# A change to a kernel

A Trainium2 kernel in raw Bass. Each change is traced through the code before it is run; then its result is given, and at the end why.

## The inputs

From the reference program:

~~~python
kernel_name = 'mk_sandwich_d1_jaxref_r4_72d827'
_drawn_inputs = setup_inputs
def setup_inputs(seed: int=0):
    np.random.seed(seed)
    _w = jnp.asarray
    def _L0_attn_setup():
        import jax, jax.numpy as jnp
        import numpy as np
        D_MODEL = 256
        NUM_HEADS = 16
        D_H = D_MODEL // NUM_HEADS
        BATCH, SEQ = (4, 512)
        key = jax.random.key(seed)
        kx, kq, kk, kv, ko = jax.random.split(key, 5)
        sigma = (2.0 / (D_MODEL + D_MODEL)) ** 0.5
        def trunc(k):
            return jax.random.truncated_normal(k, -3.0, 3.0, (D_MODEL, D_MODEL), dtype=jnp.float32) * sigma
        return {'x': jax.random.normal(kx, (BATCH, SEQ, D_MODEL), dtype=jnp.float32), 'Wq': trunc(kq), 'Wk': trunc(kk), 'Wv': trunc(kv), 'Wo': trunc(ko)}
    _L0_attn_in = _L0_attn_setup()
    def _L0_ffn_setup():
        import jax, jax.numpy as jnp
        import numpy as np
        ALPHA = 1.702
        LIMIT = 7.0
        TOP_K = 2
        key = jax.random.key(seed)
        ks = jax.random.split(key, 4)
        B, S, H, E, I = (2, 256, 256, 8, 512)
        return {'hidden_states': jax.random.normal(ks[0], (B, S, H), jnp.float32), 'router_weight': jax.random.normal(ks[1], (E, H), jnp.float32), 'router_bias': jnp.zeros((E,), jnp.float32), 'gate_up_proj': jax.random.normal(ks[2], (E, H, 2 * I), jnp.float32) * 0.02, 'gate_up_bias': jnp.zeros((E, 2 * I), jnp.float32), 'down_proj': jax.random.normal(ks[3], (E, I, H), jnp.float32) * 0.02, 'down_bias': jnp.zeros((E, H), jnp.float32)}
    _L0_ffn_in = _L0_ffn_setup()
    _d = {'L0_attn_x': _L0_attn_in['x'], 'L0_attn_Wq': _L0_attn_in['Wq'], 'L0_attn_Wk': _L0_attn_in['Wk'], 'L0_attn_Wv': _L0_attn_in['Wv'], 'L0_attn_Wo': _L0_attn_in['Wo'], 'L0_ffn_router_weight': _L0_ffn_in['router_weight'], 'L0_ffn_router_bias': _L0_ffn_in['router_bias'], 'L0_ffn_gate_up_proj': _L0_ffn_in['gate_up_proj'], 'L0_ffn_gate_up_bias': _L0_ffn_in['gate_up_bias'], 'L0_ffn_down_proj': _L0_ffn_in['down_proj'], 'L0_ffn_down_bias': _L0_ffn_in['down_bias']}
    _x0 = _d['L0_attn_x']
    _d['L0_attn_x'] = jax.random.normal(jax.random.fold_in(jax.random.key(seed), 1), (8, 1024, 256), dtype=_x0.dtype)
    del _x0
    return _d
def setup_inputs(seed=0):
    import zlib
    import numpy as np
    out = dict(_drawn_inputs(seed))
    spreads = {'L0_ffn_router_bias': (0.0, 0.486),
     'L0_ffn_gate_up_bias': (0.0, 0.1),
     'L0_ffn_down_bias': (0.0, 0.1)}
    factors = {}
    for name, (base, spread) in spreads.items():
        noise = np.random.default_rng([zlib.crc32(name.encode()), seed]).standard_normal(out[name].shape)
        drawn = base * np.exp(spread * noise) if base else spread * noise
        out[name] = jnp.asarray(drawn.astype(out[name].dtype))
    for name, factor in factors.items():
        out[name] = (out[name] * factor).astype(out[name].dtype)
    return out
~~~

## The kernel

This version passes the check below. Parts that the changes do not touch are left out, as marked.

~~~python
from contextlib import ExitStack
import concourse.bass as bass
from concourse import mybir
ALU = mybir.AluOpType
ACT = mybir.ActivationFunctionType
AX = mybir.AxisListType
F32 = mybir.dt.float32
BF16 = mybir.dt.bfloat16
I32 = mybir.dt.int32
U32 = mybir.dt.uint32
P = 128
QUAD = 32
B, S, D = 8, 1024, 256
T = B * S
H, DH = 16, 16
KT = D // P
HALF = 512
NB = HALF // P
SB = S // P
PARTS = 3
E, I = 8, 512
TOPK = 2
KI = I // P
EPS = 1e-5
# ... lines 25 to 29 left out
ROW = D + 5
REGION = T + P
TILES = T * TOPK // P + E
DUMMY = E * REGION
SPARE = 12
ENTRIES = TILES + 4
# ... lines 36 to 48 left out
def first_stage(nc, x, wq_t, wk_t, wv_t, qk_parts, v_aug, consts):
    STORES = 4 * PARTS + 1
    STEPS = 2 * B
    ident = consts["ident"]
    with ExitStack() as ctx:
        def sb(name, shape, dt=F32):
            return ctx.enter_context(nc.sbuf_tensor(name, shape, dt))
        def sem(name):
            return ctx.enter_context(nc.semaphore(name))
        w_qk = sb("w_qk", [P, KT, 2 * D])
        w_v = sb("w_v", [P, KT, D])
        xin = sb("xin", [P, 2, NB, D])
        xn = sb("xn", [P, 2, NB, D])
        stats = sb("a_stats", [P, NB, 6])
        pad = sb("a_pad", [P, 1])
        mv = sb("a_mv", [P, NB, 2])
        var = sb("a_var", [P, NB])
        rstd = sb("a_rstd", [P, NB])
# ... lines 67 to 73 left out
        weights_in = sem("weights_in")
        x_in = [sem(f"x_in{u}") for u in range(2)]
        stats_ready, mv_ready, var_ready, rstd_ready = (sem("a_" + n) for n in ("stats", "mv", "var", "rstd"))
# ... lines 77 to 79 left out
        out_done = [sem(f"a_out{u}") for u in range(2)]
# ... lines 81 to 85 left out
        def _(sp):
# ... lines 87 to 91 left out
            def store(b, u):
                sp.wait_ge(part3, b * 8 + 4 * u + 4 + 2)
                for z in range(PARTS):
                    for m in range(4):
                        sp.dma_start(qk_t[b, u, z, m // 2, m % 2], parts[:, u, z, m]).then_inc(out_done[u], 16)
                sp.wait_ge(v_ready, b * 2 + u + 2)
                sp.dma_start(v_t[b, u], vout[:, u].rearrange("p h c d -> p h (c d)")).then_inc(out_done[u], 16)
# ... lines 99 to 141 left out
        def _(act):
# ... lines 143 to 158 left out
            def values(n, u):
                act.wait_ge(v_ps, n + 1)
                act.activation(vout[:, u, :, :, 0:DH], ps_v[:].rearrange("p c (h d) -> p h c d", d=DH),
                               ACT.Copy).then_inc(v_ready, 1)
# ... lines 163 to 175 left out
        def _(pool):
            def root(n):
                pool.wait_ge(mv_ready, n + 1)
                pool.tensor_tensor(var[:], mv[:, :, 1], consts["eps"], ALU.add).then_inc(var_ready, 1)
                pool.wait_ge(var_ready, n + 1)
                pool.tensor_tensor(rstd[:], var[:], consts["power"], ALU.pow).then_inc(rstd_ready, 1)
            def third(n, u):
                for m in range(4):
                    pool.wait_ge(part2, n * 4 + m + 1)
                    pool.tensor_tensor(parts[:, u, 2, m], rest[:, m % 2], parts[:, u, 1, m],
                                       ALU.subtract).then_inc(part3, 1)
            pool.sem_inc(part3, 2)
# ... lines 188 to 196 left out
        def _(pe):
# ... lines 198 to 219 left out
            pe.wait_ge(weights_in, 48)
# ... lines 221 to 223 left out
            with pe.Fori(0, B - 1) as b:
                for u in range(2):
                    n = b * 2 + 1 + u
                    q_and_k(n, 1 - u)
                    turn_over(n + 1, u)
# ... lines 229 to 235 stand in the diff
    EXPC = [(j, q0 := max(j * P, bank * HALF), (bank + 1) * HALF - q0)
            for bank in range(2) for j in range(SB) if j * P < (bank + 1) * HALF]
    NM, NE = len(MAXC), len(EXPC)
    RS, RE, RP, RJ = 3, 3, 16, 4
    HIGH_AT = 7
# ... lines 241 to 245 left out
    with ExitStack() as ctx:
        def sb(name, shape, dt=F32):
            return ctx.enter_context(nc.sbuf_tensor(name, shape, dt))
        def sem(name):
            return ctx.enter_context(nc.semaphore(name))
# ... lines 251 to 253 left out
        cmax = sb("cmax", [P, 2, NM])
        rmax = sb("rmax", [P, 2, SB])
        mpart = sb("mpart", [P, 2, SB], BF16)
        mrow = sb("mrow", [2 * SB, P], BF16)
        pw = sb("pw", [P, RP, HALF])
# ... lines 259 to 264 stand in the diff
        loads = [sem(f"loads{s}") for s in range(SETS * 4)]
        rows_in = [sem(f"rows_in{s}") for s in range(SETS * 4)]
        ones, carried = sem("b_ones"), sem("b_carried")
        s_scores, s_cmax = sem("s_scores"), sem("s_cmax")
        s_rmax, s_mhi, s_mlo = sem("s_rmax"), sem("s_mhi"), sem("s_mlo")
# ... lines 270 to 275 stand in the diff
        first_bank = sum(q0 < HALF for j, q0, w in EXPC)
        first_out, second_out = 11, 5
        def head(i, u, d):
            far = u * 4 + d
            return far % (SETS * 4), i + far // (SETS * 4)
        block = ctx.enter_context(nc.Block())
        @block.sync
        def _(sp):
            def load(n, slot):
                at = 0
                for z, often in ((0, 3), (1, 2), (2, 1)):
                    rows = slice(at, at + often * DH)
                    sp.dma_start(qs[rows, slot], qk_parts[n, 0, z:z + 1].broadcast_to([often, DH, S])).then_inc(loads[slot], 16)
                    sp.dma_start(ks[rows, slot], qk_parts[n, 1, 0:often]).then_inc(loads[slot], 16)
                    at += often * DH
                sp.dma_start(vs[:, slot], v_aug[n]).then_inc(loads[slot], 16)
            def turn(i, u, refill=True):
# ... lines 293 to 295 left out
                sp.dma_start(o_t[quad], ot[:]).then_inc(o_out, 16)
                if refill:
                    for d in range(4):
                        load((quad + SETS) * 4 + d, u * 4 + d)
            for n in range(SETS * 4):
                load(n, n)
            with sp.Fori(0, LOOP - 1) as i:
                for u in range(SETS):
                    turn(i, u)
# ... lines 305 to 310 stand in the diff
                pool.wait_ge(rows_sb, n + 1)
# ... lines 312 to 317 stand in the diff
            pool.wait_ge(ones, 1)
            def low(n, par):
                pool.wait_ge(s_mhi, n + 1)
                pool.tensor_tensor(mpart[:, 1], rmax[:, par], mpart[:, 0], ALU.subtract).then_inc(s_mlo, 1)
            def cut(quad, k):
# ... lines 323 to 351 left out
        def _(dve):
            for k in range(2):
                dve.sem_inc(o_copied[k], 1)
            dve.sem_inc(o_out, 16)
            def maxima(h, par, rows=True, left=None, then=None):
                for c, (i, k0, w) in enumerate(MAXC):
# ... lines 358 to 364 left out
                    if k0 + w == (i + 1) * P:
# ... lines 366 to 368 left out
                        dve.tensor_tensor_reduce(summed[:, n % RJ, 0:w], ps_s[:, c % RS, 0:w], after[:, HALF - w:HALF], 1.0, LOWEST,
                                                 ALU.add, ALU.max, dst).then_inc(s_cmax, 1)
# ... lines 371 to 376 left out
            def second_bank_out(quad):
                dve.wait_ge(pv_done, (quad + 1) * NE + RP // 4)
                dve.tensor_copy(ot[:, HALF:S], ps_o[:, HALF:S]).then_inc(o_copied[1], 1)
            def turn(i, u, heads=4, first=False):
# ... lines 381 to 386 left out
                def first_bank_out(c=first_out):
                    if c == first_out:
                        dve.wait_ge(pv_done, quad * NE + first_bank + RP // 4)
                        dve.wait_ge(o_out, quad * 16 + 16)
                        dve.tensor_copy(ot[:, 0:HALF], ps_o[:, 0:HALF]).then_inc(o_copied[0], 1)
# ... lines 392 to 397 left out
                if 0 < heads < 4:
                    dve.wait_ge(rows_ps, HEADS)
                    slot, times = head(i, u, AHEAD + heads - 2)
                    dve.wait_ge(rows_in[slot], (times + 1) * 16)
                    dve.tensor_copy(mrow[:], rows_tile).then_inc(rows_sb, 1)
            for h in range(AHEAD):
                maxima(h, h % 2, rows=(h > 0), left=(rows_in[h - 2], 16) if h >= 2 else None)
# ... lines 405 to 407 left out
                    turn(i, u)
            for quad in range((LOOP - 1) * SETS + 1, QUADS):
                turn(quad // SETS, quad % SETS, heads=max(0, min(4, HEADS - quad * 4 - AHEAD)))
            second_bank_out(QUADS - 1)
        @block.scalar
# ... lines 413 to 418 stand in the diff
            def turn(i, u, heads=4):
                quad = i * SETS + u
                for c, (j, q0, w) in enumerate(EXPC):
                    act.wait_ge(pv_done, quad * NE + c + 1)
                    for s in range(4):
# ... lines 424 to 429 left out
                        act.activation(pw[:, g % RP, 0:w], ps_e[:, g % RE, 0:w], ACT.Exp, scale=SCALE).then_inc(e_done, 1)
            for h in range(AHEAD - 1):
                if h > 0:
                    act.wait_ge(rows_ps, h)
                high(h, h % 2)
            for turns in (range(0, E), range(E, LOOP)):
# ... lines 436 to 441 stand in the diff
                turn(quad // SETS, quad % SETS, heads=max(0, min(4, HEADS - quad * 4 - AHEAD)))
        @block.tensor
        def _(pe):
            pe.sem_inc(pv_done, RP // 4)
            def max_scores(h, slot, c, first=False):
# ... lines 447 to 453 left out
                if c == TURN_AT and not first:
                    pe.wait_ge(s_mlo, h)
                    pe.wait_ge(s_cmax, h * NM + TURN_AT + 2 - RS)
                    pe.transpose(rows_tile, mpart[:].rearrange("p z i -> p (z i)"), ident_b).then_inc(rows_ps, 1)
# ... lines 458 to 463 left out
            def weigh(quad, u, c):
# ... lines 465 to 467 left out
                if c in DIAGONAL:
                    pe.wait_ge(cut_done, quad * ND + DIAGONAL.index(c) + 1)
# ... lines 470 to 475 left out
            def turn(i, u, heads=4, more=True, first=False):
                quad = i * SETS + u
                for c in range(NE):
                    for s in range(4):
# ... lines 480 to 485 left out
                        elif d == heads and m == TURN_AT and 0 < heads < 4:
                            pe.wait_ge(s_mlo, HEADS)
                            pe.transpose(rows_tile, mpart[:].rearrange("p z i -> p (z i)"), ident_b).then_inc(rows_ps, 1)
                        if c + 1 < NE:
                            exp_scores(quad, u * 4 + s, c + 1, s)
                        elif more:
                            slot, times = head(i, u, 4 + s)
                            pe.wait_ge(rows_in[slot], (times + 1) * 16)
# ... lines 494 to 503 left out
            for s in range(4):
                pe.wait_ge(rows_in[s], 16)
# ... lines 506 to 513 left out
class Marks:
    def __init__(self, sem, start):
        self.sem, self.start, self.n = sem, start, 0
    def on(self, instruction):
        instruction.then_inc(self.sem, 1)
        self.n += 1
    def wait(self, engine):
        engine.wait_ge(self.sem, self.start + self.n)
def output_stage(nc, x, o_t, rden, wo_t, router_t, router_bias, x1, xs, consts, kept, biases_of, biases, biases_in):
    STEPS = 2 * B
    CHAIN_A, CHAIN_B = 2, 14
    FIRST = 5
    base, table, expert_f = kept
    b_gu, b_dn = biases
    iota_e = consts["iota_e"]
    with ExitStack() as ctx:
        def sb(name, shape, dt=F32):
            return ctx.enter_context(nc.sbuf_tensor(name, shape, dt))
        def sem(name):
            return ctx.enter_context(nc.semaphore(name))
# ... lines 534 to 539 left out
        on = sb("on", [P, KT, HALF])
        xin = sb("c_xin", [P, 2, NB, D])
        minus = sb("c_minus", [P, NB])
        y = sb("c_y", [P, NB, D])
        x1_sb = sb("x1_sb", [P, 2, NB, D])
        h = sb("c_h", [P, 2, NB, ROW])
        h_t = sb("h_t", [P, KT, HALF])
        stats = sb("c_stats", [P, 2, NB, 6])
        mv = sb("c_mv", [P, 2, NB, 2])
        var = sb("c_var", [P, 2, NB])
        rstd = sb("c_rstd", [P, 2, NB])
        pad = sb("c_pad", [P, 16])
# ... lines 552 to 565 left out
        zeros = sb("zeros", [P, NB, ROW])
# ... lines 567 to 580 left out
        weights_in, rd_ready = sem("c_weights_in"), sem("c_rd_ready")
# ... lines 582 to 585 left out
        on_ready, w_ps, mv_ready, var_ready, rstd_ready, x1_ready, h_ready, h_free = (sem("c_" + n) for n in (
# ... lines 587 to 598 left out
        x1_v = x1.rearrange("(b u c p) d -> b u p c d", b=B, u=2, p=P)
# ... lines 600 to 603 left out
        def _(sp):
            for k in range(2):
                sp.dma_start(den[:, k * HALF:(k + 1) * HALF], den_v[:, k * HALF:(k + 1) * HALF]).then_inc(den_in[k], 16)
            sp.dma_start(w_o[:], wo_t.rearrange("(k p) n -> p k n", p=P)).then_inc(weights_in, 16)
            sp.dma_start(w_r[:], router_t.rearrange("(k p) n -> p k n", p=P)).then_inc(weights_in, 16)
            sp.dma_start(bias_r[:], router_bias.rearrange("(a e) -> a e", a=1).broadcast_to([P, E])).then_inc(weights_in, 16)
            def load(b, u):
                for t in range(KT):
                    sp.dma_start(o_in[:, u, t], o_v[b, u, t, 0]).then_inc(loads[u], 16)
            def load_rden(b, u):
                for t in range(KT):
                    sp.dma_start(rd_in[:, u, t], rd_v[b, u, t].unsqueeze(1).broadcast_to([H // KT, DH, HALF])).then_inc(loads[u], 16)
            def load_x(b, u):
                sp.dma_start(xin[:, u], x_v[b, u]).then_inc(x_loads[u], 16)
            def store(b, u):
                sp.wait_ge(x1_ready, b * 2 + u + 1)
                sp.dma_start(x1_v[b, u], x1_sb[:, u]).then_inc(stored[u], 16)
# ... lines 621 to 623 left out
            for u in range(2):
                sp.wait_ge(rd_ready, u + 1)
                sp.dma_start(rden[:, u * HALF:(u + 1) * HALF], den[:, u * HALF:(u + 1) * HALF]).then_inc(rd_out[u], 16)
# ... lines 627 to 630 left out
            sp.dma_start(b_gu[:].rearrange("p e m -> p (e m)"), biases_of[0]).then_inc(biases_in, 16)
            sp.dma_start(b_dn[:].rearrange("p e d -> p (e d)"),
                         biases_of[1].rearrange("(a e) d -> a (e d)", a=1).broadcast_to([P, E * D])).then_inc(biases_in, 16)
# ... lines 634 to 642 left out
            for k in range(SPARE // NB):
                sp.dma_start(xs[DUMMY + k * NB * P:DUMMY + (k + 1) * NB * P, :].rearrange("(c p) d -> p c d", p=P),
                             zeros[:]).then_inc(zeros_out, 16)
            sp.wait_ge(zero_at_ready, 1)
            for u in range(2):
                sp.wait_ge(scattered[u], B * NB * TOPK * 16)
            for e in range(E):
                row = sp.value_load(zero_at[0:1, e:e + 1], min_val=0, max_val=E * REGION - P)
                sp.dma_start(xs[bass.ds(row, P), :], zeros[:, 0]).then_inc(zeros_out, 16)
            for u in range(2):
                sp.wait_ge(stored[u], (B + 1) * 16)
            sp.wait_ge(zeros_out, (E + SPARE // NB) * 16)
        @block.vector
        def _(dve):
            dve.memset(sel[:, NB], 0.0)
            for e in range(E):
                last = dve.memset(base[:, e:e + 1], float(e * REGION))
            last.then_inc(base_set, 1)
            dve.memset(zeros[:], 0.0).then_inc(zeroed, 1)
            for u in range(2):
                dve.sem_inc(stored[u], 16)
            for k in range(2):
                dve.wait_ge(den_in[k], 16)
                dve.reciprocal(den[:, k * HALF:(k + 1) * HALF], den[:, k * HALF:(k + 1) * HALF]).then_inc(rd_ready, 1)
# ... lines 667 to 673 stand in the diff
                dve.wait_ge(loads[u], (b + 1) * 4 * 16)
                dve.tensor_tensor(on[:], o_in[:, u], rd_in[:, u], ALU.mult).then_inc(on_ready, 1)
            def moments(mark, src, k):
                for c in range(NB):
                    last = dve.bn_stats(stats[:, k, c], src(c))
                mark.on(last)
                mark.wait(dve)
                dve.memset(pad[:, k:k + 1], 0.0)
                for c in range(NB):
                    last = dve.bn_aggr(mv[:, k, c], stats[:, k, c])
                last.then_inc(mv_ready, 1)
            def choose(n, mark):
                dve.wait_ge(r_ps, n + 1)
                mark.on(dve.tensor_tensor(logits[:], ps_rv, bias_r[:].unsqueeze(1).broadcast_to([P, NB, E]), ALU.add))
                mark.wait(dve)
# ... lines 689 to 692 left out
                mark.wait(dve)
                dve.tensor_tensor(diff[:], top[:], top[:, :, 0:1].broadcast_to([P, NB, E]), ALU.subtract).then_inc(ex_in, 1)
# ... lines 695 to 697 left out
                mark.wait(dve)
                mark.on(dve.tensor_copy(at_f[:], top_at[:, :, 0:TOPK]))
                mark.wait(dve)
                for k in range(TOPK):
                    last = dve.tensor_tensor(hot[:, :, k], iota_e.unsqueeze(1).broadcast_to([P, NB, E]),
                                             at_f[:, :, k:k + 1].broadcast_to([P, NB, E]), ALU.is_equal)
                mark.on(last)
                mark.wait(dve)
                dve.tensor_tensor(sel[:, 0:NB], hot[:, :, 0], hot[:, :, 1], ALU.add).then_inc(sel_ready, 1)
            def place(n, u, mark):
                dve.wait_ge(ex_ready, n + 1)
                mark.on(dve.reduce_sum(total[:], ex[:], AX.X))
                mark.wait(dve)
                mark.on(dve.reciprocal(rtotal[:], total[:]))
                mark.wait(dve)
# ... lines 713 to 719 stand in the diff
                mark.on(dve.tensor_tensor(base, base, ps_k[:, NB * E:(NB + 1) * E], ALU.add))
                for k in range(TOPK):
                    last = dve.tensor_tensor(prod[:, :, k], hot[:, :, k], pos[:], ALU.mult)
                mark.on(last)
                mark.wait(dve)
                mark.on(dve.reduce_sum(slot_f[:].rearrange("p c k -> p (c k)"), prod[:].rearrange("p c k e -> p (c k) e"), AX.X))
                mark.wait(dve)
                dve.tensor_copy(slot_i[:, u], slot_f[:].rearrange("p c k -> p (c k)")).then_inc(slots_ready, 1)
            def turn(n, u, ahead=None, before=True):
                a, r = Marks(chain_a, n * CHAIN_A), Marks(chain_b, (n - 1) * CHAIN_B)
                dve.wait_ge(w_ps, n + 1)
                moments(a, lambda c: ps_w[:, u, c], 0)
                dve.wait_ge(mv_ready, n * 2 + 1)
                dve.tensor_scalar(minus[:], mv[:, 0, :, 0], -1.0, None, ALU.mult).then_inc(minus_ready, 1)
# ... lines 734 to 736 left out
                dve.wait_ge(rstd_ready, n * 2 + 1)
# ... lines 738 to 749 left out
                dve.wait_ge(rstd_ready, n * 2 + 2)
# ... lines 751 to 763 left out
            dve.wait_ge(chain_b, STEPS * CHAIN_B)
# ... lines 765 to 767 left out
            mark.wait(dve)
            mark.on(dve.tensor_tensor(above[:], count[:].unsqueeze(2).broadcast_to([P, E, T // P]),
                                      consts["tile_at"][:, 0:T // P].unsqueeze(1).broadcast_to([P, E, T // P]), ALU.is_gt))
            mark.wait(dve)
            mark.on(dve.reduce_sum(n_tiles[:], above[:], AX.X))
            mark.wait(dve)
# ... lines 774 to 776 left out
            mark.wait(dve)
            mark.on(dve.reduce_sum(ends[:], upto[:], AX.X))
            mark.wait(dve)
            mark.on(dve.tensor_tensor(past[:], ends[:].unsqueeze(1).broadcast_to([P, ENTRIES, E]),
                                      consts["tile"].unsqueeze(2).broadcast_to([P, ENTRIES, E]), ALU.is_le))
            mark.wait(dve)
            mark.on(dve.tensor_tensor(moved[:], past[:], step[:].unsqueeze(1).broadcast_to([P, ENTRIES, E]), ALU.mult))
            mark.on(dve.reduce_sum(entry[:, 1], past[:], AX.X))
            mark.wait(dve)
# ... lines 786 to 812 left out
        def _(pool):
            def root(n, k):
# ... lines 815 to 817 left out
                pool.tensor_tensor(rstd[:, k], var[:, k], consts["power"], ALU.pow).then_inc(rstd_ready, 1)
            def scatter(n, u, half):
                if half == 0:
                    pool.wait_ge(slots_ready, n + 1)
                    pool.tensor_tensor(pad[:, 4 + u:5 + u], consts["row"], consts["row"], ALU.add)
                for k in (range(FIRST), range(FIRST, NB * TOPK))[half]:
                    pool.indirect_dma_start(out=xs, out_offset=bass.IndirectOffsetOnAxis(slot_i[:, u, k:k + 1], 0),
                                            in_=h[:, u, k // TOPK], in_offset=None).then_inc(scattered[u], 16)
            def turn(n, u, done=None, before=True):
# ... lines 827 to 830 left out
                if done is not None:
                    pool.wait_ge(scattered[u], done * NB * TOPK * 16)
                pool.sem_inc(h_free, 1)
# ... lines 834 to 843 left out
            for u in range(2):
                pool.wait_ge(scattered[u], B * NB * TOPK * 16)
        @block.tensor
        def _(pe):
            pe.wait_ge(weights_in, 48)
# ... lines 849 to 878 left out
            project(0, 0)
            turn(0, 0, before=False)
            with pe.Fori(0, B - 1) as b:
                turn(b * 2 + 1, 1)
# ... lines 883 to 889 stand in the diff
        def sb(name, shape, dt=F32):
            return ctx.enter_context(nc.sbuf_tensor(name, shape, dt))
        def sem(name):
            return ctx.enter_context(nc.semaphore(name))
        xin = sb("d_xin", [P, 2, ROW])
        w_gu = sb("w_gu", [P, 2, KT, 2 * I])
        is_it = sb("is_it", [P, 2, TOPK])
        part_of = sb("part_of", [P, 2, TOPK])
        weight = sb("weight", [P, TILES + 3])
        place = sb("place", [P, TILES + 3], I32)
        place_now = sb("place_now", [P, 2], I32)
        pad = sb("d_pad", [P, 1])
# ... lines 902 to 904 left out
        up = sb("up", [P, KI, P])
        mid = sb("mid", [P, KI, P])
        act_h = sb("act_h", [P, 2, KI, P])
        biased = sb("biased", [P, 2, D])
# ... lines 909 to 914 left out
        xt_ps, xt_ready, gu_ps, gate_ready, sig_ready, up_ready, mid_ready, act_ready, y_ps, y_biased, y_ready = (
            sem("d_" + n) for n in ("xt_ps", "xt_ready", "gu_ps", "gate_ready", "sig_ready", "up_ready", "mid_ready",
                                    "act_ready", "y_ps", "y_biased", "y_ready"))
        y_out, one_more = sem("d_y_out"), sem("d_one_more")
        is_ready, part_ready, taken, y_free, place_ready, carried = (sem("d_" + n) for n in (
# ... lines 920 to 922 left out
        def _(sp):
            def slots(j):
                return sp.value_load(table[0:1, 0, bass.ds(j, 1)], min_val=0, max_val=DUMMY + (SPARE - 1) * P)
            def load(j, u):
                sp.dma_start(xin[:, u], xs[bass.ds(slots(j), P), :]).then_inc(x_in[u], 16)
            def load_weights(n, u):
                e = sp.value_load(table[0:1, 1, bass.ds(n, 1)], min_val=0, max_val=E - 1)
                sp.dma_start(w_gu[:, u:u + 1], gate_up[bass.ds(e, 1)].rearrange("e (k p) n -> p e k n", p=P)).then_inc(w_in[u], 16)
# ... lines 931 to 935 left out
            with sp.Fori(0, TILES // 2) as i:
                j = i * 2
                for u in range(2):
                    sp.wait_ge(xt_ps, j + u + 2)
                    load(j + u + 3, 1 - u)
                    sp.wait_ge(gu_ps, 2 * (j + u) + 2)
                    load_weights(j + u + 2, u)
            for u in range(2):
                sp.wait_ge(x_in[u], (TILES // 2 + 2 - u) * 16)
                sp.wait_ge(w_in[u], (TILES // 2 + 1) * 16)
        @block.vector
        def _(dve):
            def expert_of(n):
                return dve.value_load(table[0:1, 1, bass.ds(n, 1)], min_val=0, max_val=E - 1)
            def destine(n, i, u):
                dve.wait_ge(x_in[u], i * 16 + 16)
# ... lines 952 to 958 stand in the diff
                e = expert_of(n)
                dve.wait_ge(gu_ps, 2 * n + 1)
                for m in range(KI):
                    last = dve.tensor_scalar(gate[:, u, m], ps_g[:, u, 0, m], b_gu[:, bass.ds(e, 1), m], LIMIT, ALU.add, ALU.min)
# ... lines 963 to 965 left out
                for m in range(KI):
                    last = dve.tensor_scalar(up[:, m], ps_g[:, u, 1, m], b_gu[:, bass.ds(e, 1), KI + m], LIMIT + 1, ALU.add, ALU.min)
# ... lines 968 to 970 left out
                dve.scalar_tensor_tensor(mid[:], up[:], 1 - LIMIT, gate[:, u], ALU.max, ALU.mult).then_inc(mid_ready, 1)
                dve.wait_ge(mid_ready, n + 1)
                dve.wait_ge(sig_ready, n + 1)
                dve.tensor_tensor(act_h[:, u], mid[:], sig[:, u], ALU.mult).then_inc(act_ready, 1)
            def bias_rows(n, u):
                e = expert_of(n)
                dve.wait_ge(y_ps, n + 1)
                dve.wait_ge(y_ready, n + 1)
                dve.tensor_tensor(biased[:, u], ps_y[:, u, 0:D], b_dn[:, bass.ds(e, 1)], ALU.add).then_inc(y_biased, 1)
            dve.wait_ge(biases_in, 2 * 16)
            dve.tensor_scalar(b_gu[:, :, KI:2 * KI], b_gu[:, :, KI:2 * KI], 1.0, None, ALU.add).then_inc(one_more, 1)
# ... lines 982 to 990 left out
        def _(act):
            act.preload_act_table(ACT.Sigmoid)
            def rows(n, u):
                act.wait_ge(xt_ps, n + 1)
                act.activation(x_t[:, u], ps_x[:], ACT.Copy).then_inc(xt_ready, 1)
            def sigmoid(n, u):
                act.wait_ge(gate_ready, n + 1)
                act.activation(sig[:, u], gate[:, u], ACT.Sigmoid, scale=ALPHA).then_inc(sig_ready, 1)
            act.sem_inc(y_ready, 2)
# ... lines 1000 to 1015 stand in the diff
                pool.wait_ge(y_ready, n + 3)
                pool.tensor_tensor(place_now[:, u:u + 1], place[:, bass.ds(n, 1)], consts["zero"].bitcast(I32), ALU.add).then_inc(place_ready, 1)
# ... lines 1018 to 1027 stand in the diff
            with pool.Fori(1, TILES // 2) as i:
                for u in range(2):
                    n = i * 2 + u
                    pool.wait_ge(y_out, n * 16)
                    pool.sem_inc(y_free, 1)
                    send(n, u)
            pool.wait_ge(y_out, TILES * 16)
        @block.tensor
        def _(pe):
            def expert_of(n):
                return pe.value_load(table[0:1, 1, bass.ds(n, 1)], min_val=0, max_val=E - 1)
# ... lines 1039 to 1053 left out
            pe.wait_ge(taken, 2)
# ... lines 1055 to 1058 left out
            pe.wait_ge(taken, 4)
            turn_rows(1)
            def turn(n, i, u, first=False):
                gate_or_up(n + 1, i + u, 1 - u, 0, first)
                pe.wait_ge(x_in[u], i * 16 + 32)
                pe.wait_ge(taken, 2 * (n + 3))
# ... lines 1065 to 1068 left out
                for m in range(KI):
                    last = pe.matmul(ps_y[:, u, 0:D], act_h[:, u, m], w_dn[:, bass.ds(e, 1), m], start=(m == 0), stop=(m == KI - 1))
                last.then_inc(y_ps, 1)
            pe.wait_ge(weights_in, E * 16)
            for u in range(2):
                turn(u, 0, u, first=(u == 0))
# ... lines 1075 to 1172 stand in the diff
        return nc.dram_tensor(name, shape, dt, kind="Internal").ap()
    qk_parts = scratch("qk_parts", [B * H, 2, PARTS, DH, S], BF16)
    v_aug = scratch("v_aug", [B * H, P, SB, 2 * DH])
    o_t = scratch("o_t", [B * H // 4, P, S])
# ... lines 1177 to 1183 stand in the diff
        c32 = sb("c32", list(const32.shape))
        c16 = sb("c16", list(const16.shape), BF16)
        expert_f = sb("expert_f", [P, ENTRIES])
# ... lines 1187 to 1194 stand in the diff
        consts, at = {}, 0
        for name, width in COLUMNS:
            consts[name] = c32[:, at:at + width]
            at += width
# ... lines 1199 to 1211 stand in the diff
    import numpy as np
    index = np.arange(P)
    wide = {
# ... lines 1215 to 1221 stand in the diff
                                              if wide[n].ndim > 1 else wide[n].astype(np.float32)[None, :], (P, w))
                              for n, w in COLUMNS], axis=1)
    after = index[None, :] > index[:, None]
    const16 = np.concatenate([np.eye(P), np.ones((P, P)), after, np.zeros((P, HALF - P)), np.where(after, MASKED, 0)], axis=1)
    return np.ascontiguousarray(const32), const16.astype(np.float32)
def kernel(L0_attn_x, L0_attn_Wq, L0_attn_Wk, L0_attn_Wv, L0_attn_Wo, L0_ffn_router_weight, L0_ffn_router_bias,
           L0_ffn_gate_up_proj, L0_ffn_gate_up_bias, L0_ffn_down_proj, L0_ffn_down_bias):
    import numpy as np
# ... lines 1230 to 1232 left out
    arrays = {
        "x": L0_attn_x, "wq_t": np.asarray(L0_attn_Wq).T, "wk_t": np.asarray(L0_attn_Wk).T,
# ... lines 1235 to 1249 left out
~~~

## The check

Each version is built for the chip and then run in the instruction-level simulator with its race detector on. The run must end, and the outputs must be finite and agree with the reference within bounds. A version can fail by a data race, a semaphore race, a deadlock, NaN or inf, wrong values, a read of memory that it has not written, or a refusal by the build. The simulator fills memory that was never written with NaN and refuses most reads of bytes that still belong to an earlier tile.

## Change 1, to the kernel above

~~~diff
--- before.py
+++ after.py
@@ -229,7 +229,7 @@
                     v(n, 1 - u)
             q_and_k(STEPS - 1, 1)
             v(STEPS - 1, 1)
-def attention_stage(nc, qk_parts, v_aug, o_t, ident_b, after, load_expert):
+def attention_stage(nc, qk_parts, v_aug, o_t, ident_b, after, load_expert, acc, acc_zero):
     HEADS, QUADS = B * H, B * H // 4
     SETS, AHEAD = 3, 6
     MAXC = [(i, k0, min(HALF, (i + 1) * P - k0)) for i in range(SB) for k0 in range(0, (i + 1) * P, HALF)]
@@ -259,6 +259,7 @@
         ot = sb("ot", [P, S])
         pad = sb("b_pad", [P, 2])
         summed = sb("summed", [P, RJ, HALF], BF16)
+        blank = sb("blank", [P, 1, T * D // P // E])
         ps_s = ctx.enter_context(nc.psum_tensor("ps_s", [P, RS, HALF], F32))
         ps_e = ctx.enter_context(nc.psum_tensor("ps_e", [P, RE, HALF], F32))
         ps_o = ctx.enter_context(nc.psum_tensor("ps_o", [P, S], F32))
@@ -270,6 +271,8 @@
         rows_ps, rows_sb = sem("rows_ps"), sem("rows_sb")
         e_scores, e_done = sem("e_scores"), sem("e_done")
         pv_done, cut_done = sem("pv_done"), sem("cut_done")
+        blank_set = sem("blank_set")
+        acc_v = acc[P:].rearrange("(p g n) d -> p g (n d)", p=P, g=E)
         o_copied = [sem(f"o_copied{k}") for k in range(2)]
         o_out = sem("o_out")
         rows_tile = ps_s[0:2 * SB, RS - 1, 0:P // 2].bitcast(BF16)
@@ -305,6 +308,7 @@
             for quad in range((LOOP - 1) * SETS, QUADS):
                 turn(quad // SETS, quad % SETS, refill=quad + SETS < QUADS)
             sp.wait_ge(o_out, (QUADS + 1) * 16)
+            sp.wait_ge(acc_zero, (E + 1) * 16)
         @block.gpsimd
         def _(pool):
             def rows(n, slot):
@@ -312,6 +316,7 @@
                 pool.wait_ge(carried, n + 1)
                 pool.tensor_tensor(pad[:, 1:2], pad[:, 0:1], pad[:, 0:1], ALU.add).then_inc(carried, 1)
                 pool.dma_start(qs[ROWS:ROWS_M, slot], mrow[:]).then_inc(rows_in[slot], 16)
+            pool.memset(blank[:], 0.0).then_inc(blank_set, 1)
             pool.memset(pad[:, 0:1], 0.0).then_inc(carried, 1)
             pool.wait_ge(carried, 1)
             pool.memset(ks[ROWS:ROWS_M], -1.0).then_inc(ones, 1)
@@ -413,6 +418,8 @@
         def _(act):
             act.preload_act_table(ACT.Exp)
             act.sem_inc(e_done, RE)
+            act.wait_ge(blank_set, 1)
+            act.dma_start(acc[0:P], blank[:, 0, 0:D]).then_inc(acc_zero, 16)
             def high(h, par):
                 act.wait_ge(s_rmax, h + 1)
                 act.activation(mpart[:, 0], rmax[:, par], ACT.Copy).then_inc(s_mhi, 1)
@@ -436,6 +443,7 @@
                 with act.Fori(turns.start, turns.stop) as i:
                     if turns.start == 0:
                         load_expert(act, i)
+                        act.dma_start(acc_v[:, bass.ds(i, 1)], blank[:]).then_inc(acc_zero, 16)
                     for u in range(SETS):
                         turn(i, u)
             for quad in range(LOOP * SETS, QUADS):
@@ -667,7 +675,7 @@
             dve.wait_ge(weights_in, 48)
             dve.wait_ge(base_set, 1)
             for u in range(2):
-                last = dve.tensor_scalar(h[:, u, :, D + 4], consts["place"], float((u - 2) * TOPK * HALF), None, ALU.add)
+                last = dve.tensor_scalar(h[:, u, :, D + 4], consts["place"], float((u - 2) * HALF), None, ALU.add)
             last.then_inc(places_set, 1)
             dve.wait_ge(places_set, 1)
             def normalise(n, b, u):
@@ -713,7 +721,7 @@
                 mark.on(dve.tensor_tensor(h[:, u, :, D:D + 2], ex[:, :, 0:TOPK],
                                           rtotal[:].unsqueeze(2).broadcast_to([P, NB, TOPK]), ALU.mult))
                 mark.on(dve.tensor_copy(h[:, u, :, D + 2:D + 4], at_f[:]))
-                mark.on(dve.tensor_scalar(h[:, u, :, D + 4], h[:, u, :, D + 4], float(2 * TOPK * HALF), None, ALU.add))
+                mark.on(dve.tensor_scalar(h[:, u, :, D + 4], h[:, u, :, D + 4], float(2 * HALF), None, ALU.add))
                 dve.wait_ge(k_ps, n + 1)
                 mark.on(dve.tensor_tensor(pos[:], ps_kv, base.unsqueeze(1).broadcast_to([P, NB, E]), ALU.add))
                 mark.wait(dve)
@@ -883,7 +891,7 @@
                 turn(b * 2 + 2, 0)
             turn(STEPS - 1, 1, ahead=False)
             rank(STEPS - 1)
-def expert_stage(nc, xs, ys, gate_up, w_dn, biases, loaded, consts, table, expert_f):
+def expert_stage(nc, xs, acc, acc_zero, gate_up, w_dn, biases, loaded, consts, table, expert_f, load_x1):
     b_gu, b_dn = biases
     weights_in, biases_in = loaded
     with ExitStack() as ctx:
@@ -952,7 +960,7 @@
                 dve.tensor_scalar(is_it[:, u], xin[:, u, D + 2:D + 4], expert_f[:, bass.ds(n, 1)], None, ALU.is_equal).then_inc(is_ready, 1)
                 dve.wait_ge(is_ready, n + 1)
                 dve.tensor_tensor(part_of[:, u], is_it[:, u], xin[:, u, D:D + 2], ALU.mult).then_inc(part_ready, 1)
-                dve.tensor_tensor(place[:, bass.ds(n, 1)], xin[:, u, D + 4:D + 5], is_it[:, u, 1:2], ALU.add).then_inc(taken, 1)
+                dve.tensor_tensor(place[:, bass.ds(n, 1)], xin[:, u, D + 4:D + 5], consts["row"], ALU.max).then_inc(taken, 1)
                 dve.wait_ge(part_ready, n + 1)
                 dve.reduce_sum(weight[:, bass.ds(n, 1)], part_of[:, u], AX.X).then_inc(taken, 1)
             def hidden(n, i, u):
@@ -1000,16 +1008,18 @@
             rows(0, 0)
             rows(1, 1)
             sigmoid(0, 0)
-            with act.Fori(0, TILES // 2) as i:
-                j = i * 2
-                for u in range(2):
-                    n = j + u
-                    rows(n + 2, u)
-                    sigmoid(n + 1, 1 - u)
-                    act.wait_ge(y_biased, n + 1)
-                    act.wait_ge(taken, 2 * (n + 1))
-                    act.wait_ge(y_free, n + 1)
-                    act.activation(y[:, u], biased[:, u], ACT.Copy, scale=weight[:, bass.ds(n, 1)]).then_inc(y_ready, 1)
+            for pairs in (range(0, T // P), range(T // P, TILES // 2)):
+                with act.Fori(pairs.start, pairs.stop) as i:
+                    if pairs.start == 0:
+                        load_x1(act, i)
+                    for u in range(2):
+                        n = i * 2 + u
+                        rows(n + 2, u)
+                        sigmoid(n + 1, 1 - u)
+                        act.wait_ge(y_biased, n + 1)
+                        act.wait_ge(taken, 2 * (n + 1))
+                        act.wait_ge(y_free, n + 1)
+                        act.activation(y[:, u], biased[:, u], ACT.Copy, scale=weight[:, bass.ds(n, 1)]).then_inc(y_ready, 1)
         @block.gpsimd
         def _(pool):
             def send(n, u):
@@ -1018,10 +1028,11 @@
                 pool.wait_ge(place_ready, n + 1)
                 pool.wait_ge(carried, n + 1)
                 pool.tensor_tensor(pad[:], consts["zero"], consts["zero"], ALU.add).then_inc(carried, 1)
-                pool.indirect_dma_start(out=ys, out_offset=bass.IndirectOffsetOnAxis(place_now[:, u:u + 1], 0),
-                                        in_=y[:, u], in_offset=None).then_inc(y_out, 16)
+                pool.indirect_dma_start(out=acc, out_offset=bass.IndirectOffsetOnAxis(place_now[:, u:u + 1], 0),
+                                        in_=y[:, u], in_offset=None, compute_op=ALU.add).then_inc(y_out, 16)
             pool.sem_inc(y_free, 2)
             pool.sem_inc(carried, 1)
+            pool.wait_ge(acc_zero, (E + 1) * 16)
             send(0, 0)
             pool.wait_ge(y_out, 16)
             send(1, 1)
@@ -1075,98 +1086,84 @@
             with pe.Fori(1, TILES // 2) as i:
                 for u in range(2):
                     turn(i * 2 + u, i, u)
-def combine_stage(nc, ys, x1, out):
+def combine_stage(nc, acc, x1, x1_in, out):
+    STEPS = 2 * B
+    RA, RO = 6, 3
     with ExitStack() as ctx:
         def sb(name, shape, dt=F32):
             return ctx.enter_context(nc.sbuf_tensor(name, shape, dt))
         def sem(name):
             return ctx.enter_context(nc.semaphore(name))
-        CHAIN = 2
-        rows = sb("rows", [P, 2, NB, TOPK, D])
-        x1_in = sb("x1_in", [P, 2, NB, D])
-        both = sb("both", [P, NB, D])
+        moe = sb("moe", [P, RA, NB, D])
         normed = sb("normed", [P, 2, NB, D])
-        res = sb("res", [P, 2, NB, D])
-        stats = sb("e_stats", [P, NB, 6])
-        mv = sb("e_mv", [P, NB, 2])
-        std = sb("e_std", [P, NB])
-        rstd = sb("e_rstd", [P, NB])
+        res = sb("res", [P, RO, NB, D])
+        stats = sb("e_stats", [P, 2, NB, 6])
+        mv = sb("e_mv", [P, 2, NB, 2])
+        std = sb("e_std", [P, 2, NB])
+        rstd = sb("e_rstd", [P, 2, NB])
         pad = sb("e_pad", [P, 1])
-        rows_in = [sem(f"e_rows_in{u}") for u in range(2)]
-        x1_loaded = [sem(f"x1_loaded{u}") for u in range(2)]
-        chain, both_ready, mv_ready, std_ready, normed_ready, added = (sem("e_" + n) for n in (
-            "chain", "both_ready", "mv_ready", "std_ready", "normed_ready", "added"))
-        out_done = [sem(f"e_out{u}") for u in range(2)]
-        ys_v = ys[TOPK:].rearrange("(b u c p k) d -> b u p c (k d)", b=B, u=2, p=P, k=TOPK)
-        x1_v = x1.rearrange("(b u c p) d -> b u p c d", b=B, u=2, p=P)
-        out_v = out.rearrange("b (u c p) d -> b u p c d", u=2, p=P)
+        moe_in = [sem(f"e_moe_in{u}") for u in range(RA)]
+        out_done = [sem(f"e_out{u}") for u in range(RO)]
+        stats_ready, mv_ready, std_ready, rstd_ready, normed_ready, added = (sem("e_" + n) for n in (
+            "stats_ready", "mv_ready", "std_ready", "rstd_ready", "normed_ready", "added"))
+        acc_v = acc[P:].rearrange("(p s c) d -> s p c d", p=P, s=STEPS)
+        out_v = out.rearrange("b t d -> (b t) d").rearrange("(p s c) d -> s p c d", p=P, s=STEPS)
         block = ctx.enter_context(nc.Block())
         @block.sync
         def _(sp):
-            def load_rows(b, u):
-                sp.dma_start(rows[:, u].rearrange("p c k d -> p c (k d)"), ys_v[b, u]).then_inc(rows_in[u], 16)
-            def load_x1(b, u):
-                sp.dma_start(x1_in[:, u], x1_v[b, u]).then_inc(x1_loaded[u], 16)
-            def store(b, u):
-                sp.wait_ge(added, b * 2 + u + 3)
-                sp.dma_start(out_v[b, u], res[:, u]).then_inc(out_done[u], 16)
-            for u in range(2):
-                load_rows(0, u)
-                load_x1(0, u)
-            with sp.Fori(0, B - 1) as b:
-                for u in range(2):
-                    sp.wait_ge(both_ready, b * 2 + u + 1)
-                    load_rows(b + 1, u)
-                    store(b, u)
-                    load_x1(b + 1, u)
-            for u in range(2):
-                store(B - 1, u)
-            for u in range(2):
-                sp.wait_ge(out_done[u], (B + 1) * 16)
+            def load(n):
+                sp.dma_start(moe[:, n % RA], acc_v[n]).then_inc(moe_in[n % RA], 16)
+            for n in range(RA):
+                load(n)
+            for n in range(STEPS):
+                if n + RA < STEPS:
+                    sp.wait_ge(normed_ready, n + 1)
+                    load(n + RA)
+                sp.wait_ge(added, n + 1)
+                sp.dma_start(out_v[n], res[:, n % RO]).then_inc(out_done[n % RO], 16)
+            for u in range(RO):
+                sp.wait_ge(out_done[u], len(range(u, STEPS, RO)) * 16)
         @block.gpsimd
         def _(pool):
-            pool.sem_inc(added, 2)
-            for u in range(2):
-                pool.sem_inc(out_done[u], 16)
-            with pool.Fori(0, B) as b:
-                for u in range(2):
-                    pool.wait_ge(normed_ready, b * 2 + u + 2)
-                    pool.wait_ge(x1_loaded[u], (b + 1) * 16)
-                    pool.wait_ge(out_done[u], (b + 1) * 16)
-                    pool.tensor_tensor(res[:, u], normed[:, u], x1_in[:, u], ALU.add).then_inc(added, 1)
+            pool.wait_ge(x1_in, T // P * 16)
+            for n in range(STEPS):
+                pool.wait_ge(normed_ready, n + 1)
+                if n >= RO:
+                    pool.wait_ge(out_done[n % RO], n // RO * 16)
+                pool.tensor_tensor(res[:, n % RO], normed[:, n % 2], x1[:, n * NB:(n + 1) * NB], ALU.add).then_inc(added, 1)
         @block.scalar
         def _(act):
             act.preload_act_table(ACT.Sqrt)
-            with act.Fori(0, 2 * B) as n:
+            for n in range(STEPS):
                 act.wait_ge(mv_ready, n + 1)
-                act.activation(std[:], mv[:, :, 1], ACT.Sqrt, bias=EPS).then_inc(std_ready, 1)
+                act.activation(std[:, n % 2], mv[:, n % 2, :, 1], ACT.Sqrt, bias=EPS).then_inc(std_ready, 1)
         @block.vector
         def _(dve):
-            dve.sem_inc(normed_ready, 1)
-            with dve.Fori(0, B) as b:
-                for u in range(2):
-                    n = b * 2 + u
-                    mark = Marks(chain, n * CHAIN)
-                    dve.wait_ge(rows_in[u], (b + 1) * 16)
-                    dve.wait_ge(normed_ready, n + 1)
-                    dve.tensor_tensor(both[:], rows[:, u, :, 0], rows[:, u, :, 1], ALU.add).then_inc(both_ready, 1)
-                    dve.wait_ge(both_ready, n + 1)
-                    for c in range(NB):
-                        last = dve.bn_stats(stats[:, c], both[:, c])
-                    mark.on(last)
-                    mark.wait(dve)
-                    dve.memset(pad[:], 0.0)
-                    for c in range(NB):
-                        last = dve.bn_aggr(mv[:, c], stats[:, c])
-                    last.then_inc(mv_ready, 1)
-                    dve.wait_ge(std_ready, n + 1)
-                    mark.on(dve.reciprocal(rstd[:], std[:]))
-                    mark.wait(dve)
-                    dve.wait_ge(added, n + 1)
-                    for c in range(NB):
-                        last = dve.tensor_scalar(normed[:, u, c], both[:, c], mv[:, c, 0:1], rstd[:, c:c + 1], ALU.subtract, ALU.mult)
-                    last.then_inc(normed_ready, 1)
-                    assert mark.n == CHAIN, mark.n
+            def moments(n):
+                dve.wait_ge(moe_in[n % RA], (n // RA + 1) * 16)
+                for c in range(NB):
+                    last = dve.bn_stats(stats[:, n % 2, c], moe[:, n % RA, c])
+                last.then_inc(stats_ready, 1)
+                dve.wait_ge(stats_ready, n + 1)
+                dve.memset(pad[:], 0.0)
+                for c in range(NB):
+                    last = dve.bn_aggr(mv[:, n % 2, c], stats[:, n % 2, c])
+                last.then_inc(mv_ready, 1)
+            def normalise(n):
+                dve.wait_ge(std_ready, n + 1)
+                dve.reciprocal(rstd[:, n % 2], std[:, n % 2]).then_inc(rstd_ready, 1)
+                dve.wait_ge(rstd_ready, n + 1)
+                if n >= 2:
+                    dve.wait_ge(added, n - 1)
+                for c in range(NB):
+                    last = dve.tensor_scalar(normed[:, n % 2, c], moe[:, n % RA, c], mv[:, n % 2, c, 0:1],
+                                             rstd[:, n % 2, c:c + 1], ALU.subtract, ALU.mult)
+                last.then_inc(normed_ready, 1)
+            moments(0)
+            for n in range(1, STEPS):
+                moments(n)
+                normalise(n - 1)
+            normalise(STEPS - 1)
 def ffn_attention_kernel(nc, x, wq_t, wk_t, wv_t, wo_t, router_t, router_bias, gate_up, gate_up_bias, down, down_bias,
                          const32, const16, out):
     def scratch(name, shape, dt=F32):
@@ -1177,7 +1174,7 @@
     rden = scratch("rden", [B * H, S])
     x1 = scratch("x1", [T, D])
     xs = scratch("xs", [DUMMY + SPARE * P, ROW])
-    ys = scratch("ys", [TOPK * (T + 1), D])
+    acc = scratch("acc", [T + P, D])
     with ExitStack() as ctx:
         def sb(name, shape, dt=F32):
             return ctx.enter_context(nc.sbuf_tensor(name, shape, dt))
@@ -1187,8 +1184,8 @@
         base = sb("base", [P, E])
         table = sb("table", [P, 2, ENTRIES], I32)
         w_dn = sb("w_dn", [P, E, KI, D])
-        consts_in, weights_in, biases_in = (ctx.enter_context(nc.semaphore(n)) for n in (
-            "consts_in", "expert_weights_in", "expert_biases_in"))
+        consts_in, weights_in, biases_in, acc_zero, x1_in = (ctx.enter_context(nc.semaphore(n)) for n in (
+            "consts_in", "expert_weights_in", "expert_biases_in", "acc_zero", "x1_in"))
         def load_expert(engine, e):
             engine.dma_start(w_dn[:, bass.ds(e, 1)], down[bass.ds(e, 1)].rearrange("e (k p) n -> p e k n", p=P)).then_inc(weights_in, 16)
         opening_stage(nc, const32, const16, c32, c16, consts_in)
@@ -1199,13 +1196,17 @@
         for n, name in enumerate(("ident_b", "ones_b", "before_b")):
             consts[name] = c16[:, n * P:(n + 1) * P]
         first_stage(nc, x, wq_t, wk_t, wv_t, qk_parts, v_aug, consts)
-        attention_stage(nc, qk_parts, v_aug, o_t, consts["ident_b"], c16[:, 3 * P:3 * P + HALF], load_expert)
+        attention_stage(nc, qk_parts, v_aug, o_t, consts["ident_b"], c16[:, 3 * P:3 * P + HALF], load_expert, acc, acc_zero)
         b_gu = sb("b_gu", [P, E, 2 * KI])
         b_dn = sb("b_dn", [P, E, D])
         output_stage(nc, x, o_t, rden, wo_t, router_t, router_bias, x1, xs, consts, (base[:], table, expert_f),
                      (gate_up_bias, down_bias), (b_gu, b_dn), biases_in)
-        expert_stage(nc, xs, ys, gate_up, w_dn, (b_gu, b_dn), (weights_in, biases_in), consts, table, expert_f)
-        combine_stage(nc, ys, x1, out)
+        x1_sb = sb("x1_all", [P, T // P, D])
+        x1_v = x1.rearrange("(p n) d -> p n d", p=P)
+        def load_x1(engine, n):
+            engine.dma_start(x1_sb[:, bass.ds(n, 1)], x1_v[:, bass.ds(n, 1)]).then_inc(x1_in, 16)
+        expert_stage(nc, xs, acc, acc_zero, gate_up, w_dn, (b_gu, b_dn), (weights_in, biases_in), consts, table, expert_f, load_x1)
+        combine_stage(nc, acc, x1_sb, x1_in, out)
 COLUMNS = (("ident", P), ("iota_e", E), ("row", 1), ("region", E), ("tile_at", ENTRIES), ("tile", ENTRIES),
            ("not_after", E * E), ("eps", NB), ("power", NB), ("place", NB), ("zero", 1))
 def constants():
@@ -1215,7 +1216,7 @@
         "ident": np.eye(P), "iota_e": np.arange(E), "row": index.reshape(P, 1), "region": np.arange(E) * REGION,
         "tile_at": np.arange(ENTRIES) * P, "tile": np.arange(ENTRIES),
         "not_after": (np.arange(E)[None, :] <= np.arange(E)[:, None]).reshape(-1),
-        "place": TOPK * (index[:, None] + P * np.arange(NB)[None, :] + 1), "zero": np.zeros(1),
+        "place": index[:, None] + P * np.arange(NB)[None, :] + P, "zero": np.zeros(1),
         "eps": np.full(NB, EPS), "power": np.full(NB, -0.5),
     }
     const32 = np.concatenate([np.broadcast_to(wide[n].astype(np.float32).reshape(-1 if wide[n].ndim == 1 else P, w)
~~~

### Trace

1. Hunks in order.
- attention_stage: takes `acc, acc_zero`; adds `blank` [P,1,2048] F32, semaphore `blank_set`, view `acc_v`. SP gains a final wait, Pool a memset, ACT one wait, one DMA, and one DMA per trip in its first loop.
- output_stage: column D+4 of `h` now steps by HALF, not TOPK*HALF.
- expert_stage: `place` becomes max(xin column, `row`); ACT's loop is split with `load_x1`; Pool's scatter adds into `acc` after a wait on `acc_zero`.
- combine_stage: rewritten, unrolled over 16 steps with rings moe 6, res 3, normed/stats/mv/std/rstd 2.
- Top: `ys` gives way to `acc` [8320,256]; `x1_all` [P,64,D]; semaphores `acc_zero`, `x1_in`; constant `place` redefined.

2. Zeroing shapes. `acc[P:]` has 8192 rows; `(p g n) d` with p=128, g=8 leaves n=8, so the last dim is 8*256 = 2048. `blank` is T*D//P//E = 2097152/128/8 = 2048. Slice `acc_v[:, bass.ds(i, 1)]` is [128,1,2048], equal to `blank`. The head `acc[0:P]` is [128,256], equal to `blank[:, 0, 0:D]`. Trips i=0..7 plus the head cover all 8320 rows.

3. Zeroing order. Does ACT read `blank` before it is set? `act.wait_ge(blank_set, 1)` precedes both DMAs, and Pool's memset is placed before any of its visible waits. Increments: 1+8 DMAs give 144 = `(E + 1) * 16`. Several DMAs share the semaphore, which would make a partial wait unsafe, since the Trainium skill says DMAs in flight may fill each other's counts; only the full total is waited. SP waits for 144 before the stage closes, so `blank` is not reused while being read. `acc_zero` belongs to the outer context and lives on.

4. Space. The attention stage grows by 8 KiB and the printed buffers (pw 32 KiB, w_dn 32 KiB, ot, summed) are far from filling the partition; several declarations are left out, so no total can be formed. In the expert stage x1_all takes 64 KiB, w_dn 32 KiB, w_gu 16 KiB, b_dn 8 KiB, and the other printed buffers a few KiB each. Combine: moe 24, normed 8, res 12 KiB beside x1_all. No sign of overflow.

5. Places. Constant: p + 128c + 128. Initial offset (u-2)*512: u=0 gives -1024, u=1 gives -512. Each turn on a given u adds 1024 before use: first turns 0 and 512, b=7 gives 7168 and 7680. Result 128 + b*1024 + u*512 + c*128 + p, that is token + 128; the last is 8319, the last row of `acc`. The values are exact in fp32.

6. Do padding rows repeat an index inside one accumulating DMA? The skill's DMA page says a repeated destination row in one scatter loses addends. Padding rows of `xs` come from `zeros`, so the column is 0 and `max(0, row)` is p: 128 distinct rows below 128. A real row is at least 128, so the max leaves it alone. A tile is one expert's, and a token's two choices go to different expert regions, so no token occurs twice in one tile. Distinct throughout.

7. Do successive accumulates overlap? A token's second expert hits the same `acc` row from another tile, and the same padding rows recur. send(0), then `pool.wait_ge(y_out, 16)`, then send(1); trip i=1, u=0 waits 32 before send(2); n=135 waits 2160. Each accumulate starts after all earlier ones have completed. The first waits for 144 on `acc_zero`. Accumulate is issued from GpSimd, the side that is allowed to do it, and both ends are F32.

8. Removed dependence on is_it in `place`. The new operand `consts["row"]` is [P,1], as is `xin[:, u, D + 4:D + 5]`; destination I32 as before. xin is covered by `dve.wait_ge(x_in[u], i * 16 + 16)`. `taken` still rises by two per tile. Pool reads `place` after `y_ready` n+3, and ACT's y write follows `act.wait_ge(taken, 2 * (n + 1))`. Reuse of xin: SP waits xt_ps j+u+2; PE waits `taken` 2*(n+3) ahead, though the transposing lines there are left out; the read moves nowhere, so the same mark covers it.

9. ACT loop split. T//P = 64, TILES//2 = 68: ranges 0..63 and 64..67, n from 0 to 135, as before. load_x1 runs 64 times, filling x1_all[:, i] from row p*64+i. x1 in DRAM is complete: SP in output_stage waits `stored[u]` for (B+1)*16. Only Pool in combine reads x1_all, after `x1_in` reaches 64*16 = 1024, the full total.

10. Layout in combine. acc_v[n] is row p*64 + n*4 + c past the padding; `x1[:, n*NB:(n+1)*NB]` is p*64 + n*4 + c; out_v flattens (b t) and splits the same way. All three agree, so the token order holds. Reads of `acc` follow the expert stage's `pool.wait_ge(y_out, TILES * 16)`.

11. moe ring. load(n+6) waits `normed_ready` n+1, after normalise(n) has last read the slot; bn_stats(n) precedes that on DVE with a completion wait. Load 15 waits for 10. moe_in waits: n=0 16, n=6 32, n=12 48, with one load in flight per semaphore.

12. The removed `normed_ready` wait on DVE protected single buffers; are the doubles safe? Order: moments 0, 1, normalise 0, moments 2, normalise 1. bn_stats(2) rewrites stats[0]: normalise(0) has waited std_ready 1, hence mv_ready 1, hence bn_aggr(0) done. bn_aggr(2) rewrites mv[0]: ACT's read is covered by std_ready 1; normalise(0)'s scalar reads lie ahead on the same FIFO engine, with bn_stats(2)'s completion wait between. RAW: bn_stats to bn_aggr through stats_ready, rstd through rstd_ready, mv through mv_ready and std_ready.

13. std[n%2] at n=2: ACT waits mv_ready 3, which follows reciprocal(0). normed: normalise(2) waits added 1, normalise(15) waits 14. res: Pool n=3 waits out_done[0] 16, n=15 waits 80, the fifth store. Final SP waits: 6, 5, 5 stores. These match.

14. Can combine lock? SP n=0 needs normed_ready 1 from loads 0 and 1, already issued; moments(6) needs load 6, issued after normalise(0), which DVE runs earlier. Pool n=3 needs store 0, which follows added 1. No cycle.

15. No fault is established. The riskiest new access is the read-modify-write scatter into `acc`; `pool.wait_ge(y_out, n * 16)` and the max with `row` close it. Residual doubt lies in left-out declarations and the builder's handling of the accumulating indirect form. The forecast is a pass.

Verdict before the run: it passes the check (chance of passing: 84 in 100).

### Result

The version passed the check. It also gave the right result on a Trainium2 chip.

## Why change 1 passed

A near version failed with a data race:

~~~text
RaceCondition: Single-core race (core 0)
WRITE(up) without proper synchronization with prior op READ(blank) that updates acc_zero to 144, but this WRITE only waited on acc_zero >= 0. The prior op is SDMA packets on HWDGE queue of Activation (qActDynamicHW) engines 0,1,2,3,4,5,6,7,8,9,10,11,12,13,14,15 (#16 on engine 0).
[cut]
~~~

From that version to this one (the hunks that bear on the fault; 6 others are left out):

~~~diff
--- before.py
+++ after.py
@@ -309,4 +309,5 @@
                 turn(quad // SETS, quad % SETS, refill=quad + SETS < QUADS)
             sp.wait_ge(o_out, (QUADS + 1) * 16)
+            sp.wait_ge(acc_zero, (E + 1) * 16)
         @block.gpsimd
         def _(pool):
~~~

The rule, from the message, is that an engine may rewrite a buffer only after a wait covers the Activation-queue DMA reading it. The place most easily broken is `blank`. It lives inside `attention_stage`, yet nine DMAs on the Activation queue read it: the head `acc[0:P]` and one per trip for i = 0 to 7. Together they raise `acc_zero` to 9 × 16 = 144. Once the stage closes, later buffers can take its bytes.

In this version SP ends with `sp.wait_ge(acc_zero, (E + 1) * 16)`, so every read of `blank` has completed before the stage ends.

The near version lacks that line, though the reads were issued the same way. Its message names both sides: WRITE(`up`), the expert stage's DVE buffer, against READ(`blank`), the read that brings `acc_zero` to 144, with the writer having waited only for `acc_zero >= 0`. Pool's `pool.wait_ge(acc_zero, (E + 1) * 16)` in `expert_stage` stands in this version, and the printed hunk does not touch it. It precedes the scatter and does not hold DVE's writes to `up`.

That `up` lies on the bytes of `blank` is inferred from the message; no addresses are printed.

The trace in hindsight. The forecast was right. Step 3 decided it: it counted 144, tied SP's closing wait to the reuse of `blank`, and noted that only the full total is waited on a shared semaphore. That is the hazard of the near run. Step 4 formed no space total because declarations are left out, and step 8 rested partly on unprinted transposing lines. The pass settles the open doubts of step 15: the allocation fits, and the builder accepts the accumulating indirect scatter. The chip's right result bears out the scatter order of step 7 for this run.

To carry over. When a stage issues DMAs that read a buffer scoped to that stage, check that some engine waits for their full completion count before the stage closes; a wait on one engine in the next stage does not hold another engine's writes to the reused bytes.
